# A change to a kernel

A Trainium2 kernel in Tile for eight cores. Each change is traced through the code before it is run; then its result is given, and at the end why.

## The inputs

From the reference program:

~~~python
kernel_name = 'mk_adj_preln_d1_adj_256_38f256'
_drawn_inputs = setup_float32
def setup_float32(seed: int = 0):
    np.random.seed(seed)
    _w = jnp.asarray
    def _rec_inputs():
        import jax
        import jax.numpy as jnp
        _gk = jax.random.key(0)
        x = -0.0005207 + 1.001 * jax.random.normal(jax.random.fold_in(_gk, 1), (8192, 256), jnp.float32)
        _w = (1.0 + jnp.arange(8192, dtype=jnp.float32)) ** -0.5
        _w = _w / _w.mean()
        _pij = jnp.clip(0.000488281 * _w[:, None] * _w[None, :], 0.0, 1.0)
        _a = jax.random.uniform(jax.random.fold_in(_gk, 2), (8192, 8192)) < _pij
        _a = jnp.logical_or(_a, jnp.eye(8192, dtype=bool))
        _af = _a.astype(jnp.float32)
        adj = _af
        return x, adj
    x, adj = _rec_inputs()
    def _L0_gnn_setup():
        import jax, jax.numpy as jnp
        import numpy as np
        N = 8192
        F = 256
        NEG_INF = -9000000000000000.0
        ALPHA = 0.2
        THRESH = 1e-06
        key = jax.random.key(0)
        k1, k2, k3, k4 = jax.random.split(key, 4)
        x = jax.random.normal(k1, (N, F), jnp.float32)
        h0 = jax.random.normal(k2, (N, F), jnp.float32)
        limit = float(np.sqrt(6.0 / (2 * F + 1)) * 1.414)
        a = jax.random.uniform(k3, (2 * F, 1), jnp.float32, -limit, limit)
        temp = jnp.zeros((5,), jnp.float32)
        adj = jax.random.bernoulli(k4, 0.005, (N, N)).astype(jnp.float32)
        adj = jnp.maximum(adj, jnp.eye(N, dtype=jnp.float32))
        return {'x': x, 'h0': h0, 'a': a, 'temp': temp, 'adj': adj, 'l': 1}
    _L0_gnn_all = _L0_gnn_setup()
    _L0_gnn_in = {k: v for k, v in _L0_gnn_all.items() if k in ('h0', 'a', 'temp', )}
    del _L0_gnn_all
    return {
        "x": x,
        "adj": adj,
        "L0_gnn_h0": _L0_gnn_in["h0"],
        "L0_gnn_a": _L0_gnn_in["a"],
        "L0_gnn_temp": _L0_gnn_in["temp"],
    }
def setup_float32(seed=0):
    import zlib
    import numpy as np
    out = dict(_drawn_inputs(seed))
    spreads = {'L0_gnn_temp': (0.0, 0.8)}
    factors = {}
    for name, (base, spread) in spreads.items():
        noise = np.random.default_rng([zlib.crc32(name.encode()), seed]).standard_normal(out[name].shape)
        drawn = base * np.exp(spread * noise) if base else spread * noise
        out[name] = jnp.asarray(drawn.astype(out[name].dtype))
    for name, factor in factors.items():
        out[name] = (out[name] * factor).astype(out[name].dtype)
    return out
def setup_inputs():
    return {k: jnp.asarray(v).astype(jnp.bfloat16) for k, v in setup_float32(0).items()}
~~~

## The kernel

This version passes the check below.

~~~python
from contextlib import ExitStack
import numpy as np
import ml_dtypes
from concourse import mybir
BF = mybir.dt.bfloat16
F32 = mybir.dt.float32
A = mybir.AluOpType
AF = mybir.ActivationFunctionType
NA = 3
THRESH = 1e-6
EPS = 1e-5
POOL_G = (1, 3)
def input_shard_spec():
    c8 = ("core_a", "core_b", "hbm")
    return {"adj": (c8, None), "x": (c8, None), "L0_gnn_h0": (c8, None)}
def kernel(tc, ins, outs):
    nc = tc.nc
    adj, x, h0 = ins["adj"], ins["x"], ins["L0_gnn_h0"]
    a_in, temp = ins["L0_gnn_a"], ins["L0_gnn_temp"]
    out = outs[0]
    groups = [list(range(8))]
    p = np.arange(128)
    ident_d = nc.inline_tensor(np.eye(128).astype(ml_dtypes.bfloat16), name="c_ident")
    jm = np.zeros((128, 132), np.float32)
    jm[:, :128] = (p[:, None] % 32 == p[None, :] % 32)
    jm[:, 128:] = (p[:, None] // 32 == np.arange(4)[None, :])
    jm_d = nc.inline_tensor(jm, name="c_jm")
    adjv = adj.rearrange("(qi pb ii par) (R q c) -> par pb q ii qi R c", qi=4, pb=4, ii=32, par=2, R=8, q=4)
    def rows(t):
        return t.rearrange("(q pb jj par) f -> q jj pb (par f)", q=4, pb=4, jj=32, par=2)
    xv, h0v = rows(x), rows(h0)
    outv = out.rearrange("(R q pb jj par) f -> par pb q jj R f", R=8, q=4, pb=4, jj=32, par=2)
    xs = ExitStack()
    with tc.sbuf_pool(name="p0", bufs=1) as p0, tc.sbuf_pool(name="pw", bufs=1) as pw, tc.sbuf_pool(name="pm", bufs=1) as pm:
        hm = p0.tile([128, 8, 257], BF, name="hm")
        featA = p0.tile([128, 8, NA, 256], BF, name="featA")
        sm = p0.tile([128, 64], F32, name="sm")
        coe, Ds, invD = sm[:, 0:5], sm[:, 8:16], sm[:, 16:24]
        c2p, hc1, k0, nc3, gam = (sm[:, i:i + 1] for i in range(24, 29))
        c1c = sm[:, 1:2]
        kap, fs = sm[:, 32:40], sm[:, 40:48]
        DT = p0.tile([128, 8, 2], F32, name="DT")
        D2 = p0.tile([128, 8, 8], BF, name="D2")
        ucol = p0.tile([128, 8, 4], F32, name="ucol")
        c32 = p0.tile([128, 2], F32, name="c32")
        s2sb = p0.tile([128, 128], F32, name="s2sb")
        zz = p0.tile([128, 8, 5], F32, name="zz")
        Wt = [pw.tile([128, 32, 128, 2], BF, name=f"W{b}", offset=b * 16384) for b in range(8)]
        hoff = 7 * 16384
        O_ST, O_MX, O_H = 0, 12288, 20480 + 1024
        O_R = O_H + 32896
        O_SQ = O_R + 4096
        def ht(shape, dt, name, off):
            return pw.tile(shape, dt, name=name, offset=hoff + off)
        h_all = pm.tile([128, 8, 8, 257], BF, name="h_all", offset=O_H)
        r_row = pm.tile([128, 8, 256], BF, name="r_row", offset=O_R)
        rr = r_row[:].rearrange("p R c -> p (R c)")
        with tc.psum_pool(name="acc", bufs=2) as accp, tc.psum_pool(name="s2p", bufs=2) as s2p:
            with tc.collective(replica_groups=groups, shared_outs=[r_row[:], h_all[:], featA[:]], sems=4) as c1:
                xt = ht([128, 4, 2, 256], BF, "xt", 0)
                for q in range(4):
                    eng = nc.sync if q % 2 == 0 else nc.scalar
                    eng.dma_start(out=xt[32 * q:32 * q + 32].rearrange("p pb par f -> p pb (par f)"), in_=xv[q])
                ident = ht([128, 128], BF, "ident", 12288)
                nc.gpsimd.dma_start(ident[:], ident_d[:])
                jt = ht([128, 132], F32, "jt", 12288 + 256)
                nc.gpsimd.dma_start(jt[:], jm_d[:])
                a_sb = ht([128, 4], BF, "a_sb", 13120)
                nc.gpsimd.dma_start(a_sb[:], a_in.rearrange("(w p) o -> p (w o)", w=4, p=128))
                tb = ht([128, 5], BF, "tb", 13152)
                nc.gpsimd.dma_start(tb[:], temp[:].partition_broadcast(128))
                nc.vector.memset(c32[:, 0:1], 1.0 / 32)
                nc.vector.memset(c32[:, 1:2], EPS)
                h = ht([128, 8, 256], BF, "h", 4096)
                stats = ht([128, 8, 6], F32, "stats", 13184)
                mv = ht([128, 8, 2], F32, "mv", 13376)
                rstd = ht([128, 8], F32, "rstd", 13440)
                nmr = ht([128, 8], F32, "nmr", 13472)
                for k in range(8):
                    nc.vector.bn_stats(stats[:, k], xt[:, k % 4, k // 4])
                    nc.vector.bn_aggr(mv[:, k], stats[:, k])
                nc.scalar.activation(rstd[:], mv[:, :, 1], AF.Ln, bias=c32[:, 1:2])
                nc.scalar.activation(rstd[:], rstd[:], AF.Exp, scale=-0.5)
                nc.vector.scalar_tensor_tensor(nmr[:], mv[:, :, 0], -1.0, rstd[:], A.mult, A.mult)
                for k in range(8):
                    if k >= 4:
                        nc.scalar.activation(h[:, k], xt[:, k % 4, k // 4], AF.Relu, scale=rstd[:, k:k + 1], bias=nmr[:, k:k + 1])
                    else:
                        nc.vector.tensor_scalar(h[:, k], xt[:, k % 4, k // 4], mv[:, k, 0:1], rstd[:, k:k + 1], A.subtract, A.mult)
                nc.vector.tensor_scalar(h[:, 0:4], h[:, 0:4], 0.0, None, A.max)
                hT = ht([128, 2, 8, 128], BF, "hT", 8192)
                with tc.psum_pool(name="hps", bufs=1) as hps:
                    for fc in range(2):
                        tp = hps.tile([128, 8, 128], BF, name=f"tp{fc}")
                        for k in range(8):
                            nc.tensor.transpose(tp[:, k], h[:, k, fc * 128:(fc + 1) * 128], ident[:])
                        if fc == 0:
                            nc.vector.tensor_copy(hT[:, fc], tp[:])
                        else:
                            nc.scalar.copy(hT[:, fc], tp[:])
                    rps = hps.tile([128, 256], F32, name="rps")
                    fu = hps.tile([128, 48], F32, name="fu")
                    hTq = hT[:].rearrange("f c (par pb) (q jj) -> f c q pb jj par", par=2, q=4)
                    for q in range(4):
                        for fc in range(2):
                            nc.tensor.matmul(
                                rps[32 * q:32 * q + 32, :],
                                a_sb[:, 2 + fc:3 + fc].broadcast_to([128, 32]),
                                hTq[:, fc, q],
                                start=(fc == 0), stop=(fc == 1),
                            )
                    rmine = ht([128, 256], BF, "rmine", 13504)
                    nc.scalar.activation(rmine[:], rps[:], AF.Exp, scale=0.8)
                    c1.remote_dma_broadcast_einops(r_row[:], rmine[:], remote_sem=c1.sems[0], repeat="R p c -> S p R c")
                    c1.wait_inc(c1.sems[0], 16, acquire=[r_row[:]])
                    fps = fu[:, 0:16].rearrange("p (k w) -> p k w", w=2)
                    for k in range(8):
                        for fc in range(2):
                            nc.tensor.matmul(fps[:, k], hT[:, fc, k], a_sb[:, fc::2], start=(fc == 0), stop=(fc == 1))
                    fsb = ht([128, 8, 2], F32, "fsb", 14016)
                    nc.vector.tensor_copy(fsb[:], fps)
                    mk = ht([128, 8, 4], F32, "mk", 14080)
                    nc.vector.tensor_tensor(
                        mk[:], fsb[:, :, 0:1].broadcast_to([128, 8, 4]),
                        jt[:, 128:132].unsqueeze(1).broadcast_to([128, 8, 4]), A.mult,
                    )
                    ups = fu[:, 16:48]
                    nc.tensor.matmul(ups, jt[:, 0:128], mk[:].rearrange("p a b -> p (a b)"), start=True, stop=True)
                    nc.scalar.activation(ucol[:].rearrange("p a b -> p (a b)"), ups, AF.Exp, scale=-0.8)
                    D = Ds
                    nc.scalar.activation(D, fsb[:, :, 1], AF.Exp, scale=0.2)
                    nc.vector.tensor_copy(hm[:, :, 256], D)
                    for k in range(8):
                        nc.scalar.activation(hm[:, k, 0:256], h[:, k], AF.Copy, scale=D[:, k:k + 1])
                    for hh in range(2):
                        c1.remote_dma_broadcast_einops(
                            h_all[:, :, 4 * hh:4 * hh + 4], hm[:, 4 * hh:4 * hh + 4],
                            remote_sem=c1.sems[1 + hh], repeat="R p k f -> S p R k f",
                        )
                        c1.wait_inc(c1.sems[1 + hh], 16, acquire=[h_all[:, :, 4 * hh:4 * hh + 4]])
                    nc.scalar.activation(invD, fsb[:, :, 1], AF.Exp, scale=-0.2)
                    nc.scalar.activation(coe, tb[:], AF.Exp, scale=-1.0)
                    nc.vector.tensor_scalar(coe, coe, 1.0, None, A.add)
                    nc.vector.reciprocal(coe, coe)
                    c0c, c2c, c3c = sm[:, 0:1], sm[:, 2:3], sm[:, 3:4]
                    nc.vector.tensor_scalar(c2p, c2c, -1.0, 1.0, A.mult, A.add)
                    nc.vector.tensor_scalar(hc1, c1c, 0.5, None, A.mult)
                    nc.vector.tensor_scalar(nc3, c3c, -1.0, None, A.mult)
                    omc1 = sm[:, 29:30]
                    nc.vector.tensor_scalar(omc1, c1c, -1.0, 1.0, A.mult, A.add)
                    nc.vector.tensor_tensor(k0, omc1, c0c, A.mult)
                    nc.vector.tensor_tensor(gam, omc1, k0, A.subtract)
                    nc.vector.tensor_scalar(DT[:, :, 0], D, THRESH, None, A.mult)
                    nc.vector.tensor_scalar(DT[:, :, 1], D, -THRESH, None, A.mult)
                for hh in range(2):
                    nc.scalar.activation(D2[:, :, 4 * hh:4 * hh + 4], h_all[:, :, 4 * hh:4 * hh + 4, 256], AF.Square)
                ph2p = xs.enter_context(tc.psum_pool(name="ph2", bufs=1))
                for b in range(8):
                    par_i, pb_i = b // 4, b % 4
                    W = Wt[b]
                    Wf = W[:].rearrange("p k i t -> p k (i t)").bitcast(F32)
                    halves = ((0, 1024), (1024, 2048)) if b == 0 else ((0, 2048),)
                    sts = []
                    for g in range(4):
                        n = 4 * b + g
                        st = pm.tile([128, 2048], BF, name=f"st{n % 3}", offset=O_ST + 4096 * (n % 3))
                        for q in range(4):
                            nc.sync.dma_start(out=st[32 * q:32 * q + 32].rearrange("p (R c) -> p R c", R=8), in_=adjv[par_i, pb_i, q][:, g])
                        mx = pm.tile([128, 2048], BF, name=f"mx{n % 2}", offset=O_MX + 4096 * (n % 2))
                        eng = nc.gpsimd if g in POOL_G else nc.vector
                        for lo, hi in halves:
                            nc.vector.tensor_scalar(mx[:, lo:hi], rr[:, lo:hi], ucol[:, b, g:g + 1], None, A.max)
                            eng.tensor_tensor(st[:, lo:hi], st[:, lo:hi], mx[:, lo:hi], A.mult)
                            nc.vector.transpose(
                                Wf[:, lo // 64:hi // 64, 32 * g:32 * g + 32],
                                st[:, lo:hi].bitcast(F32).rearrange("p (k j) -> p k j", j=32),
                            )
                    acc = accp.tile([128, 257], F32, name="acc")
                    n = 0
                    for R in range(8):
                        for par in range(2):
                            for pb in range(4):
                                nc.tensor.matmul(
                                    acc[:], W[:, 4 * R + pb, :, par], h_all[:, R, 4 * par + pb, :],
                                    start=(n == 0), stop=(n == 63),
                                )
                                n += 1
                    s2 = s2p.tile([128, 132], F32, name="s2")
                    nr = 1 if b == 6 else 4
                    for r0 in range(0, 8, nr):
                        i = (r0 // nr) % 2
                        if b == 6:
                            sq = pm.tile([128, 4 * nr, 128, 2], BF, name=f"sqs{i}", offset=O_SQ + 2048 * i)
                        elif b == 7:
                            sq = pm.tile([128, 4 * nr, 128, 2], BF, name=f"sqe{i}", offset=8192 * i)
                        else:
                            sq = ht([128, 4 * nr, 128, 2], BF, f"sq{i}", 8192 * i)
                        nc.scalar.activation(sq[:], W[:, 4 * r0:4 * r0 + 4 * nr], AF.Square)
                        for R in range(r0, r0 + nr):
                            for par in range(2):
                                for pb in range(4):
                                    nc.tensor.matmul(
                                        s2[32 * pb:32 * pb + 32, 0:128],
                                        D2[:, R, 4 * par + pb:4 * par + pb + 1].broadcast_to([128, 32]),
                                        sq[:, 4 * (R - r0) + pb, :, par],
                                        start=(R == 0 and par == 0), stop=(R == 7 and par == 1),
                                    )
                    nc.scalar.copy(s2sb[:], s2[:, 0:128])
                    nc.tensor.matmul(s2[:, 128:129], s2sb[:], c32[:, 0:1], start=True, stop=True, skip_group_check=True)
                    zr, S2n, cD, tm, zD = (zz[:, b, i:i + 1] for i in range(5))
                    nc.vector.reciprocal(zr, acc[:, 256:257])
                    nc.vector.tensor_scalar(S2n, s2[:, 128:129], zr, zr, A.mult, A.mult)
                    nc.gpsimd.tensor_scalar(cD, S2n, -0.5, c2p, A.mult, A.add)
                    nc.gpsimd.tensor_tensor(zD, zr, Ds[:, b:b + 1], A.mult)
                    ft = acc[:, 0:256]
                    hb = hm[:, b, 0:256]
                    nc.scalar.activation(hb, hb, AF.Copy, scale=cD)
                    nc.vector.scalar_tensor_tensor(ft, acc[:, 0:256], zD, hb, A.mult, A.add)
                    nc.vector.tensor_scalar(hb, ft, DT[:, b, 0:1], DT[:, b, 1:2], A.min, A.max)
                    nc.vector.tensor_tensor(hb, ft, hb, A.subtract)
                    nc.gpsimd.tensor_scalar(tm, S2n, hc1, k0, A.mult, A.add)
                    nc.gpsimd.tensor_tensor(kap[:, b:b + 1], tm, invD[:, b:b + 1], A.mult)
                    nc.gpsimd.tensor_scalar(tm, tm, nc3, c1c, A.mult, A.add)
                    nc.gpsimd.tensor_tensor(fs[:, b:b + 1], tm, zr, A.mult)
                    if b == NA - 1:
                        c1.remote_dma_broadcast_einops(featA[:], hm[:, 0:NA, 0:256], remote_sem=c1.sems[3], repeat="R p k f -> S p R k f")
                        c1.wait_inc(c1.sems[3], 16, acquire=[featA[:]])
            NB = 8 - NA
            featB = pm.tile([128, 8, NB, 256], BF, name="featB", offset=0)
            with tc.collective(replica_groups=groups, shared_outs=[featB[:]], sems=1) as c2:
                c2.remote_dma_broadcast_einops(featB[:], hm[:, NA:8, 0:256], remote_sem=c2.sems[0], repeat="R p k f -> S p R k f")
                c2.wait_inc(c2.sems[0], 16, acquire=[featB[:]])
            og = [pm.tile([128, 8, 256], BF, name=f"og{b}", offset=O_H + 4096 * b) for b in range(8)]
            base = pm.tile([128, 4, 2, 256], BF, name="base", offset=O_R)
            h0t = pm.tile([128, 4, 2, 256], BF, name="h0t", offset=O_SQ)
            for q in range(4):
                nc.sync.dma_start(out=base[32 * q:32 * q + 32].rearrange("p pb par f -> p pb (par f)"), in_=xv[q])
                nc.sync.dma_start(out=h0t[32 * q:32 * q + 32].rearrange("p pb par f -> p pb (par f)"), in_=h0v[q])
            for b in range(8):
                tmp = pm.tile([128, 256], F32, name="tmp", offset=20480)
                nc.vector.scalar_tensor_tensor(tmp[:], hm[:, b, 0:256], kap[:, b:b + 1], base[:, b % 4, b // 4], A.mult, A.add)
                nc.vector.scalar_tensor_tensor(base[:, b % 4, b // 4], h0t[:, b % 4, b // 4], gam, tmp[:], A.mult, A.add)
            ph2 = [ph2p.tile([128, 2, 256], F32, name=f"ph{i}") for i in range(4)]
            with tc.collective(replica_groups=groups, shared_outs=[o[:] for o in og], sems=8) as c3:
                for b in range(8):
                    for R in range(8):
                        for k in range(NA):
                            nc.tensor.matmul(
                                ph2[b // 2][:, b % 2], Wt[b][:, 4 * R + k % 4, :, k // 4], featA[:, R, k],
                                start=(R == 0 and k == 0 and b % 2 == 0), stop=False, skip_group_check=True,
                            )
                for b in range(8):
                    for R in range(8):
                        for k in range(NB):
                            kk = NA + k
                            nc.tensor.matmul(
                                ph2[b // 2][:, b % 2], Wt[b][:, 4 * R + kk % 4, :, kk // 4], featB[:, R, k],
                                start=False, stop=(R == 7 and k == NB - 1), skip_group_check=True,
                            )
                    nc.vector.scalar_tensor_tensor(base[:, b % 4, b // 4], ph2[b // 2][:, b % 2], fs[:, b:b + 1], base[:, b % 4, b // 4], A.mult, A.add)
                    c3.remote_dma_broadcast_einops(og[b][:], base[:, b % 4, b // 4], remote_sem=c3.sems[b], repeat="R p f -> S p R f")
                    c3.wait_inc(c3.sems[b], 16, acquire=[og[b][:]])
                    for q in range(4):
                        eng = (nc.sync, nc.scalar)[q % 2]
                        eng.dma_start(out=outv[b // 4, b % 4, q], in_=og[b][32 * q:32 * q + 32])
            xs.close()
~~~

## The check

Each version is built for the chip and then run in the instruction-level simulator with its race detector on. The run must end, and the outputs must be finite and agree with the reference within bounds. A version can fail by a data race, a semaphore race, a deadlock, NaN or inf, wrong values, a read of memory that it has not written, or a refusal by the build. The simulator fills memory that was never written with NaN and refuses most reads of bytes that still belong to an earlier tile. Tile gives a tile its slot at its first write; tiles of one tag take their slots in the order in which the code first writes them, while other ready work may be reordered; a deadlock over slots is found when the kernel is built.

## Change 1, to the kernel above

~~~diff
--- before.py
+++ after.py
@@ -32,7 +32,7 @@
     outv = out.rearrange("(R q pb jj par) f -> par pb q jj R f", R=8, q=4, pb=4, jj=32, par=2)
     xs = ExitStack()
     with tc.sbuf_pool(name="p0", bufs=1) as p0, tc.sbuf_pool(name="pw", bufs=1) as pw, tc.sbuf_pool(name="pm", bufs=1) as pm:
-        hm = p0.tile([128, 8, 257], BF, name="hm")
+        hm = p0.tile([128, 8, 258], BF, name="hm")
         featA = p0.tile([128, 8, NA, 256], BF, name="featA")
         sm = p0.tile([128, 64], F32, name="sm")
         coe, Ds, invD = sm[:, 0:5], sm[:, 8:16], sm[:, 16:24]
@@ -46,17 +46,17 @@
         s2sb = p0.tile([128, 128], F32, name="s2sb")
         zz = p0.tile([128, 8, 5], F32, name="zz")
         Wt = [pw.tile([128, 32, 128, 2], BF, name=f"W{b}", offset=b * 16384) for b in range(8)]
-        hoff = 7 * 16384
+        hoff = 6 * 16384
         O_ST, O_MX, O_H = 0, 12288, 20480 + 1024
-        O_R = O_H + 32896
+        O_R = O_H + 33024
         O_SQ = O_R + 4096
         def ht(shape, dt, name, off):
             return pw.tile(shape, dt, name=name, offset=hoff + off)
-        h_all = pm.tile([128, 8, 8, 257], BF, name="h_all", offset=O_H)
+        h_all = pm.tile([128, 8, 8, 258], BF, name="h_all", offset=O_H)
         r_row = pm.tile([128, 8, 256], BF, name="r_row", offset=O_R)
         rr = r_row[:].rearrange("p R c -> p (R c)")
         with tc.psum_pool(name="acc", bufs=2) as accp, tc.psum_pool(name="s2p", bufs=2) as s2p:
-            with tc.collective(replica_groups=groups, shared_outs=[r_row[:], h_all[:], featA[:]], sems=4) as c1:
+            with tc.collective(replica_groups=groups, shared_outs=[r_row[:], h_all[:], featA[:]], sems=6) as c1:
                 xt = ht([128, 4, 2, 256], BF, "xt", 0)
                 for q in range(4):
                     eng = nc.sync if q % 2 == 0 else nc.scalar
@@ -76,28 +76,33 @@
                 mv = ht([128, 8, 2], F32, "mv", 13376)
                 rstd = ht([128, 8], F32, "rstd", 13440)
                 nmr = ht([128, 8], F32, "nmr", 13472)
-                for k in range(8):
-                    nc.vector.bn_stats(stats[:, k], xt[:, k % 4, k // 4])
-                    nc.vector.bn_aggr(mv[:, k], stats[:, k])
-                nc.scalar.activation(rstd[:], mv[:, :, 1], AF.Ln, bias=c32[:, 1:2])
-                nc.scalar.activation(rstd[:], rstd[:], AF.Exp, scale=-0.5)
-                nc.vector.scalar_tensor_tensor(nmr[:], mv[:, :, 0], -1.0, rstd[:], A.mult, A.mult)
-                for k in range(8):
-                    if k >= 4:
-                        nc.scalar.activation(h[:, k], xt[:, k % 4, k // 4], AF.Relu, scale=rstd[:, k:k + 1], bias=nmr[:, k:k + 1])
-                    else:
-                        nc.vector.tensor_scalar(h[:, k], xt[:, k % 4, k // 4], mv[:, k, 0:1], rstd[:, k:k + 1], A.subtract, A.mult)
-                nc.vector.tensor_scalar(h[:, 0:4], h[:, 0:4], 0.0, None, A.max)
+                for hh in range(2):
+                    ks = slice(4 * hh, 4 * hh + 4)
+                    for k in range(4 * hh, 4 * hh + 4):
+                        nc.vector.bn_stats(stats[:, k], xt[:, k % 4, k // 4])
+                        nc.vector.bn_aggr(mv[:, k], stats[:, k])
+                    nc.scalar.activation(rstd[:, ks], mv[:, ks, 1], AF.Ln, bias=c32[:, 1:2])
+                    nc.scalar.activation(rstd[:, ks], rstd[:, ks], AF.Exp, scale=-0.5)
+                    nc.vector.scalar_tensor_tensor(nmr[:, ks], mv[:, ks, 0], -1.0, rstd[:, ks], A.mult, A.mult)
+                    for k in range(4 * hh, 4 * hh + 4):
+                        if hh == 0 or k == 7:
+                            nc.scalar.activation(h[:, k], xt[:, k % 4, k // 4], AF.Relu, scale=rstd[:, k:k + 1], bias=nmr[:, k:k + 1])
+                        else:
+                            nc.vector.tensor_scalar(h[:, k], xt[:, k % 4, k // 4], mv[:, k, 0:1], rstd[:, k:k + 1], A.subtract, A.mult)
+                            nc.vector.tensor_scalar(h[:, k], h[:, k], 0.0, None, A.max)
                 hT = ht([128, 2, 8, 128], BF, "hT", 8192)
                 with tc.psum_pool(name="hps", bufs=1) as hps:
-                    for fc in range(2):
-                        tp = hps.tile([128, 8, 128], BF, name=f"tp{fc}")
-                        for k in range(8):
-                            nc.tensor.transpose(tp[:, k], h[:, k, fc * 128:(fc + 1) * 128], ident[:])
-                        if fc == 0:
-                            nc.vector.tensor_copy(hT[:, fc], tp[:])
-                        else:
-                            nc.scalar.copy(hT[:, fc], tp[:])
+                    tps = [hps.tile([128, 8, 128], BF, name=f"tp{fc}") for fc in range(2)]
+                    for hh in range(2):
+                        for fc in range(2):
+                            tp = tps[hh]
+                            for k in range(4):
+                                nc.tensor.transpose(tp[:, 4 * fc + k], h[:, 4 * hh + k, fc * 128:(fc + 1) * 128], ident[:])
+                            src = tp[:, 4 * fc:4 * fc + 4]
+                            if fc == 0:
+                                nc.vector.tensor_copy(hT[:, fc, 4 * hh:4 * hh + 4], src)
+                            else:
+                                nc.scalar.copy(hT[:, fc, 4 * hh:4 * hh + 4], src)
                     rps = hps.tile([128, 256], F32, name="rps")
                     fu = hps.tile([128, 48], F32, name="fu")
                     hTq = hT[:].rearrange("f c (par pb) (q jj) -> f c q pb jj par", par=2, q=4)
@@ -130,14 +135,17 @@
                     D = Ds
                     nc.scalar.activation(D, fsb[:, :, 1], AF.Exp, scale=0.2)
                     nc.vector.tensor_copy(hm[:, :, 256], D)
+                    f2q = ht([128, 8, 2], F32, "f2q", 14272)
+                    nc.vector.tensor_tensor(f2q[:], fsb[:], fsb[:], A.mult)
+                    nc.vector.tensor_tensor(hm[:, :, 257], f2q[:, :, 0], f2q[:, :, 1], A.max)
                     for k in range(8):
-                        nc.scalar.activation(hm[:, k, 0:256], h[:, k], AF.Copy, scale=D[:, k:k + 1])
-                    for hh in range(2):
+                        nc.vector.tensor_scalar(hm[:, k, 0:256], h[:, k], D[:, k:k + 1], None, A.mult)
+                    for hh in range(4):
                         c1.remote_dma_broadcast_einops(
-                            h_all[:, :, 4 * hh:4 * hh + 4], hm[:, 4 * hh:4 * hh + 4],
+                            h_all[:, :, 2 * hh:2 * hh + 2], hm[:, 2 * hh:2 * hh + 2],
                             remote_sem=c1.sems[1 + hh], repeat="R p k f -> S p R k f",
                         )
-                        c1.wait_inc(c1.sems[1 + hh], 16, acquire=[h_all[:, :, 4 * hh:4 * hh + 4]])
+                        c1.wait_inc(c1.sems[1 + hh], 16, acquire=[h_all[:, :, 2 * hh:2 * hh + 2]])
                     nc.scalar.activation(invD, fsb[:, :, 1], AF.Exp, scale=-0.2)
                     nc.scalar.activation(coe, tb[:], AF.Exp, scale=-1.0)
                     nc.vector.tensor_scalar(coe, coe, 1.0, None, A.add)
@@ -152,8 +160,7 @@
                     nc.vector.tensor_tensor(gam, omc1, k0, A.subtract)
                     nc.vector.tensor_scalar(DT[:, :, 0], D, THRESH, None, A.mult)
                     nc.vector.tensor_scalar(DT[:, :, 1], D, -THRESH, None, A.mult)
-                for hh in range(2):
-                    nc.scalar.activation(D2[:, :, 4 * hh:4 * hh + 4], h_all[:, :, 4 * hh:4 * hh + 4, 256], AF.Square)
+                nc.scalar.activation(D2[:], h_all[:, :, :, 256], AF.Square)
                 ph2p = xs.enter_context(tc.psum_pool(name="ph2", bufs=1))
                 for b in range(8):
                     par_i, pb_i = b // 4, b % 4
@@ -163,10 +170,14 @@
                     sts = []
                     for g in range(4):
                         n = 4 * b + g
-                        st = pm.tile([128, 2048], BF, name=f"st{n % 3}", offset=O_ST + 4096 * (n % 3))
+                        if b < 6 and n % 7 < 4:
+                            st = pw.tile([128, 2048], BF, name=f"sw{n % 7}", offset=7 * 16384 + 4096 * (n % 7))
+                        else:
+                            i = n % 7 - 4 if b < 6 else n % 3
+                            st = pm.tile([128, 2048], BF, name=f"st{i}", offset=O_ST + 4096 * i)
                         for q in range(4):
                             nc.sync.dma_start(out=st[32 * q:32 * q + 32].rearrange("p (R c) -> p R c", R=8), in_=adjv[par_i, pb_i, q][:, g])
-                        mx = pm.tile([128, 2048], BF, name=f"mx{n % 2}", offset=O_MX + 4096 * (n % 2))
+                        mx = pm.tile([128, 2048], BF, name=f"mx{g in POOL_G}", offset=O_MX + 4096 * (g in POOL_G))
                         eng = nc.gpsimd if g in POOL_G else nc.vector
                         for lo, hi in halves:
                             nc.vector.tensor_scalar(mx[:, lo:hi], rr[:, lo:hi], ucol[:, b, g:g + 1], None, A.max)
@@ -177,11 +188,11 @@
                             )
                     acc = accp.tile([128, 257], F32, name="acc")
                     n = 0
-                    for R in range(8):
-                        for par in range(2):
+                    for par in range(2):
+                        for R in range(8):
                             for pb in range(4):
                                 nc.tensor.matmul(
-                                    acc[:], W[:, 4 * R + pb, :, par], h_all[:, R, 4 * par + pb, :],
+                                    acc[:], W[:, 4 * R + pb, :, par], h_all[:, R, 4 * par + pb, 0:257],
                                     start=(n == 0), stop=(n == 63),
                                 )
                                 n += 1
@@ -193,6 +204,8 @@
                             sq = pm.tile([128, 4 * nr, 128, 2], BF, name=f"sqs{i}", offset=O_SQ + 2048 * i)
                         elif b == 7:
                             sq = pm.tile([128, 4 * nr, 128, 2], BF, name=f"sqe{i}", offset=8192 * i)
+                        elif b == 5:
+                            sq = pw.tile([128, 4 * nr, 128, 2], BF, name=f"sq5{i}", offset=7 * 16384 + 8192 * i)
                         else:
                             sq = ht([128, 4 * nr, 128, 2], BF, f"sq{i}", 8192 * i)
                         nc.scalar.activation(sq[:], W[:, 4 * r0:4 * r0 + 4 * nr], AF.Square)
@@ -223,8 +236,8 @@
                     nc.gpsimd.tensor_scalar(tm, tm, nc3, c1c, A.mult, A.add)
                     nc.gpsimd.tensor_tensor(fs[:, b:b + 1], tm, zr, A.mult)
                     if b == NA - 1:
-                        c1.remote_dma_broadcast_einops(featA[:], hm[:, 0:NA, 0:256], remote_sem=c1.sems[3], repeat="R p k f -> S p R k f")
-                        c1.wait_inc(c1.sems[3], 16, acquire=[featA[:]])
+                        c1.remote_dma_broadcast_einops(featA[:], hm[:, 0:NA, 0:256], remote_sem=c1.sems[5], repeat="R p k f -> S p R k f")
+                        c1.wait_inc(c1.sems[5], 16, acquire=[featA[:]])
             NB = 8 - NA
             featB = pm.tile([128, 8, NB, 256], BF, name="featB", offset=0)
             with tc.collective(replica_groups=groups, shared_outs=[featB[:]], sems=1) as c2:
~~~

### Trace

1. Hunks, in diff order.
 - `hm` and `h_all` rows go from 257 to 258; `O_R` moves by 128 B; `hoff` moves from the W7 area to the W6 area; `c1` has `sems=6`.
 - The layer norm is split into halves `hh`, with engines reassigned.
 - `tps[hh]` each hold four k for both `fc`, so a bank is filled in two parts.
 - A new tile `f2q` at 14272, and column 257 of `hm` written; the D scaling moves to VectorE; `h_all` goes out in four sends on sems 1 to 4.
 - `D2` is made by one Square.
 - New staging tiles `sw0..3` in the W7 area for `b < 6`; `mx` is renamed.
 - The matmul order is par, R, pb, with `0:257`; `sq5` is in the W7 area; the featA send uses sem 5.

2. Space. `h_all` is 8·8·258·2 = 33024 B, matching the new constant. `O_R` = 21504+33024 = 54528, `O_SQ` = 58624, and the end of `sqs1` is 62720. `pw` is 131072. `p0`, with 32 B padding, is 4128+12288+256+64+128+128+32+512+160 = 17696. The sum is 211488. The Trainium skill's SBUF page gives about 208 KiB usable, so about 1,300 B remain. The `og` tiles end at `O_H`+32768, before `base` at `O_R`; `featB` ends at 20480, and `tmp` at 21504 = `O_H`.

3. Setup tiles at `hoff` = 98304. `mk` occupies 14080 to 14208 and `f2q` 14272 to 14336, so nothing overlaps and the block ends inside 16384. W5 ends at 98304 and W7 begins at 114688, so only W6 and the `sq` tiles share these bytes.

4. Layer norm. For hh=0, `stats`, `mv`, `rstd` and `nmr` at 0..3 are written before the four ACT Relu calls read `rstd[:, k]` and `nmr[:, k]`. For hh=1, k=4,5,6 take subtract, mult, then a max per k; k=7 takes the ACT form with nmr = -mean·rstd. Every k gets its relu, including those whose grouped max was removed. The `Ln` bias `c32[:, 1:2]` is set by memset above.

5. Transposes. `tps` uses tags tp0 and tp1, one 2 KiB bank each; with rps, fu, two acc and two s2 the count is 8 banks. Is there a collision when VectorE reads `tp[:, 0:4]` while TensorE writes `tp[:, 4:8]` of the same bank? The accesses lie in one tile, and Tile serializes two engines on one bank of a tensor, the VectorE and ScalarE reads included. Does a later transpose damage the earlier half? The Trainium skill's PSUM page says a 2-byte transpose clears bits and not data, and overwrites; nothing accumulates here, and 128-element runs fill whole words. For hh=1, fc=1, k=3, slot 7 of tp1 holds h[7] columns 128 to 255 and lands in hT[:, 1, 7]. The mapping is right.

6. Column 257. `nc.vector.tensor_tensor(hm[:, :, 257], ...)` writes all eight k before the sends, so no unwritten byte travels. All f32 inputs come from `fsb`, copied earlier; the operands are SBUF. No matmul reads the column, since the moving operand is `0:257`, which agrees with `acc` [128, 257].

7. Sends. hh=0 carries k 0..1 on sem 1, and hh=3 carries k 6..7 on sem 4; each sem gets its own wait of 16 with acquire on exactly that slice. The featA send uses sem 5 only. Indices 0..5 fit `sems=6`, and no sem is shared by two streams. `D2[:]` reads all four slices, with shape [128, 8, 8] on both sides and the same R, k positions; its dependencies are the four acquires. The later in-place write `hb` of `hm` follows the sends' local reads by Tile's tracked dependency, because the slices name those bytes.

8. D scaling on VectorE: input `h[:, k]`, scalar `D[:, k:k+1]` fp32, output bf16. This is the same product as the ACT Copy, and is legal.

9. Staging. For b=0, n=0..3 uses sw0..sw3. For b=1, n=4,5,6 uses st0..st2 and n=7 uses sw0. For b=5, n=20 is st2 (20%7=6), and 21,22,23 are sw0, sw1, sw2. From b=6, i = n%3, so n=24 is st0. Each name always has one offset: sw ends at 114688+16384 = 131072, st at 12288. `mxFalse` serves g 0,2 and `mxTrue` g 1,3, with offsets 12288 and 16384, the same alternation as n%2.

10. W7 area order. Is any sw tile alive when `sq5` arrives? `sq5` squares W5, whose transposes have read the last sw tiles (21 to 23); sw3 was last used at n=17. Each sq5 tile is first written after those reads, by data dependency and then release. W7 is written at n=28, whose `mx` comes after the `mx` of n=23 in its tag's order or its sibling's; sw tiles for n=21 to 23 are filled by then or can be.

11. Could W7's transposes take the area before `sq5`, or W6's before `sq` of b=4? If so, W7 would be held to the final phase, which needs b=5 finished, and a slot cycle would arise. No data edge orders b=7 transposes after the b=5 squares. The earlier arrangement had `sq` of b=5 against W7 at the same distance of two blocks; now W6 waits on b=4 likewise. VectorE and GpSimd work per block is about as long as TensorE's, and b ≥ 6 still has only three st slots. The printed lines do not settle how the scheduler ranks the two, but priority favours the earlier lines. This remains the one open risk.

12. Other overlays. `sq0` and `sq1` for b=0 overlap the setup tiles, whose last readers (`fsb` by invD, `tb` by coe, `h` by the D scaling) come earlier and depend on no sq. `sqs` for b=6 lies beyond `r_row`; `sqe` for b=7 lies over st and mxFalse, after the transposes that W7 needs. `featB` follows `sqe`.

13. Matmul order: par 0 covers k 0..3 for all R, then par 1; n still runs 0..63 with a single start and stop. The sum is only reordered in fp32.

14. Weighing. Values, bytes, sems and banks agree in every step above. The riskiest new access is `sq5` in W7's bytes, closed on the staging side by the transposes that feed W5; whether W6 or W7 could claim its bytes early, as a build-time slot cycle, is a doubt that this trace does not settle. A pass is expected.

Verdict before the run: it passes the check (chance of passing: 77 in 100).

### Result

The version passed the check.

## Why change 1 passed

A near version read memory that it had not written, or went out of bounds:

~~~text
concourse.bass_interp.WorkerFailure: Worker process crashed during simulation: 1 (exit code 1), 5 (exit code 1), 6 (exit code 1), 7 (exit code 1), 8 (exit code 1)
Worker 1 raised RuntimeError: Attempt to read data for sbuf tensor hm_103 (id: 6) accessed memory that's partially uninitialized
(The other workers' errors are in this exception's `raised`, and on stderr.)
~~~

From that version to this one:

~~~diff
--- before.py
+++ after.py
@@ -136,4 +136,7 @@
                     nc.scalar.activation(D, fsb[:, :, 1], AF.Exp, scale=0.2)
                     nc.vector.tensor_copy(hm[:, :, 256], D)
+                    f2q = ht([128, 8, 2], F32, "f2q", 14272)
+                    nc.vector.tensor_tensor(f2q[:], fsb[:], fsb[:], A.mult)
+                    nc.vector.tensor_tensor(hm[:, :, 257], f2q[:, :, 0], f2q[:, :, 1], A.max)
                     for k in range(8):
                         nc.vector.tensor_scalar(hm[:, k, 0:256], h[:, k], D[:, k:k + 1], None, A.mult)
~~~

The change widens `hm` and `h_all` from 257 to 258 columns. The easiest thing to break is column 257. Each send into `h_all` takes whole rows, `hm[:, 2 * hh:2 * hh + 2]`, so it reads that column for two k. Otherwise only `hm[:, k, 0:256]` and `hm[:, :, 256]` are written beforehand.

`nc.vector.tensor_tensor(hm[:, :, 257], f2q[:, :, 0], f2q[:, :, 1], A.max)` fills column 257 for all eight k ahead of the sends. Its input `f2q` is written by the line above from `fsb`, and its bytes 14272 to 14336 are clear of `mk`, which ends at 14208.

The near version differs only by these lines. Its run stopped with "sbuf tensor hm_103 ... accessed memory that's partially uninitialized". The message names the tensor and not the instruction; the reader is a send into `h_all`: a broadcast with `repeat=` pushes from this core's own `hm`, and every other read of `hm` in the code stops at column 256. The deciding rule, that a read must not touch unwritten bytes, comes from the check's text and the message.

The value itself matters to nothing printed: the matmul takes `0:257` and `D2` takes column 256. Before the change the row was 257 wide and fully written, so no extra column existed.

On a chip. No chip run of this version is shown, and a pass in the simulator leaves that open.

The trace in hindsight. Step 6 decided it: it found column 257 and the line that writes it before the sends. 

Step 11 rested on a guess: "VectorE and GpSimd work per block is about as long as TensorE's" and "priority favours the earlier lines" are not settled by printed lines. Step 10's "in its tag's order or its sibling's" is loose: n=23 is in `mxTrue` and n=28 in `mxFalse`, so no single `mx` tag orders them.

The pass settles the build-time doubt: no slot cycle arose between W6, W7, `sq` and `sq5`. Step 14 called `sq5` the riskiest access, whereas the near version's failure lay in column 257, which step 6 had already closed.

To carry over. When a tile's row is widened and later sent or copied as whole rows, check that every new column is written for every row index before the first such read, even if no later instruction uses its value.
